# Gated cross-attention with a ternary-weight feed-forward block over eight batches

A Trainium2 kernel in raw Bass, and a series of changes to it. Each change is traced through the code, then its result is given.

Eight batches of four 128-row tiles pass through masked cross-attention and then a feed-forward block, with batch b's feed-forward work interleaved with a later batch's attention. Five instruction lists (SP, ScalarE, Vector, PE, Pool) are traced in Python, and `op` attaches the semaphore waits and the increment of most instructions (entries queued with `plain` carry their own), so semaphore counts order the engines. Twelve weight chunks are summed, rounded, clamped to -1..1 through two `wqn` slots, and transposed by SP into `wg`, `wu` and `wd`. For each feed-forward tile, `gate_up`, `silu` and `hidden` fill `h`; `hid_round` and `hid_cast` quantize it into `hq`; SP transposes it into one of two `hqT` slots; `down` accumulates sixteen chunks into a PSUM bank, and `finish` adds that bank, scaled by `hf`, to the tile and stores it.

## The inputs

The reference program's inputs, by name, type and shape:

~~~text
x: float32 [8, 512, 512]
ctx_2048: float32 [8, 1601, 512]
mask_BxS2_bk0: bool [8, 1601]
g_xattn: float32 [1]
g_ffn: float32 [1]
L0_ffn_w_gate: float32 [2048, 512]
L0_ffn_w_up: float32 [2048, 512]
L0_ffn_w_down: float32 [512, 2048]
~~~

## The kernel

This version passes the check below. Parts that the changes do not touch are left out, as marked.

~~~python
from contextlib import ExitStack
import concourse.bass as bass
from concourse import mybir
F32 = mybir.dt.float32
F32R = mybir.dt.float32r
BF16 = mybir.dt.bfloat16
I32 = mybir.dt.int32
U8 = mybir.dt.uint8
ALU = mybir.AluOpType
ACT = mybir.ActivationFunctionType
AX = mybir.AxisListType
NB = 8
NT = 4
T = NB * NT
D = 512
DC = D // 128
M = 1601
NS = 13
HEAD = M - 12 * 128
I = 2048
EPS = 1e-5
SCALE = float(D) ** -0.5
NEG = 1e30
MAGIC = 12582912.0
GUESS = 1597463007.0
RING = 16
KR = 4
NW = 7
ROUND_POOL = (2, 3, 9, 10)
ABS_DVE = (2, 3, 7)
class Sem:
    def __init__(self, h):
        self.h, self.n = h, 0
class Queues:
    def __init__(self, names):
        self.q = {n: [] for n in names}
        self.open = {n: [] for n in names}
        self.live = {}
    def op(self, eng, fn, waits=(), inc=None, by=1):
        def run(e):
            for s, v in waits:
                if v > 0:
                    e.wait_ge(s.h, v)
            ins = fn(e)
            if inc is not None:
                ins.then_inc(inc.h, by)
        self.q[eng].append(run)
        if inc is not None:
            inc.n += by
    def plain(self, eng, fn):
        self.q[eng].append(fn)
    def begin(self, eng, j):
        def run(e):
            cm = e.If(self.live[eng] > j)
            cm.__enter__()
            self.open[eng].append(cm)
        self.q[eng].append(run)
    def other(self, eng, body):
        def close(e):
            self.open[eng].pop().__exit__(None, None, None)
            cm = e.Else()
            cm.__enter__()
            self.open[eng].append(cm)
        def end(e):
            self.open[eng].pop().__exit__(None, None, None)
        self.q[eng].append(close)
        body()
        self.q[eng].append(end)
def flamingo(nc, x, ctxt, mask, gx, gf, wg_d, wu_d, wd_d, ident_d, lower_d, slots_d, rows_d, out):
# ... lines 70 to 72 left out
    with ExitStack() as ctx:
        def sb(name, shape, dt):
            return ctx.enter_context(nc.sbuf_tensor(name, shape, dt))
        def sem(name):
            return Sem(ctx.enter_context(nc.semaphore(name)))
# ... lines 78 to 80 left out
        S = sb("S", [128, NS, 512], F32)
# ... lines 82 to 132 left out
        P = ctx.enter_context(nc.psum_tensor("P", [128, 8, 512], F32))
        with ExitStack() as part:
            scr = part.enter_context(nc.sbuf_tensor("scr", [128, 2048], F32))
            stw = part.enter_context(nc.sbuf_tensor("stw", [128, 2, 2048], F32))
            junk = part.enter_context(nc.sbuf_tensor("junk", [128, 2048], BF16))
            stq = part.enter_context(nc.sbuf_tensor("stq", [128, 2048], F32))
        with ExitStack() as part:
            pp = part.enter_context(nc.sbuf_tensor("pp", [128, 4, 512], F32R))
            wd = part.enter_context(nc.sbuf_tensor("wd", [128, 16, D], BF16))
            hqT = part.enter_context(nc.sbuf_tensor("hqT", [128, 2, 16, 128], BF16))
            hq = part.enter_context(nc.sbuf_tensor("hq", [128, 2048], BF16))
# ... lines 144 to 148 left out
        EM = scr[:, 0:(NB - 1) * NS * NS]
# ... lines 150 to 153 left out
        O = [0, 2, 1, 3]
        ST, TB, SUM, DB = [5, 7], 6, 7, 6
        QT, KTB = [5, 7], [4, 3]
        c_in, c_mk0, c_mk, c_g = sem("c_in"), sem("c_mk0"), sem("c_mk"), sem("c_g")
        c_one = sem("c_one")
        c_v, c_pe = sem("c_v"), sem("c_pe")
        c_tab, c_row, c_tg = sem("c_tab"), sem("c_row"), sem("c_tg")
        s_x = [sem(f"s_x{b}") for b in range(NB)]
        s_wl = [sem(f"s_wl{c}") for c in range(NW)]
        s_ab, s_ad, s_ws, s_wa, s_wr, s_wp, s_wm, s_wq, s_vw = (
            sem(n) for n in ("s_ab", "s_ad", "s_ws", "s_wa", "s_wr", "s_wp", "s_wm", "s_wq", "s_vw"))
        s_wt = [[sem(f"s_wt{m}{r}") for r in range(2)] for m in range(3)]
        s_st_, s_pn, s_rs = sem("s_st_"), sem("s_pn"), sem("s_rs")
        s_xn = sem("s_xn")
        s_kt, s_h, s_l = sem("s_kt"), sem("s_h"), sem("s_l")
        s_k1 = [sem(f"s_k1_{j}") for j in range(NS)]
        s_k2 = [sem(f"s_k2_{j}") for j in range(NS)]
        s_qk, s_ss, s_tt, s_mx = (sem(n) for n in ("s_qk", "s_ss", "s_tt", "s_mx"))
        s_bx, s_dg, s_bm = sem("s_bx"), sem("s_dg"), sem("s_bm")
        s_kc, s_kn, s_sub, s_ex, s_pc, s_p, s_pv = (
            sem(n) for n in ("s_kc", "s_kn", "s_sub", "s_ex", "s_pc", "s_p", "s_pv"))
        s_fi, s_fin, s_tk = sem("s_fi"), sem("s_fin"), sem("s_tk")
        s_a0, s_ac, s_su, s_pt = sem("s_a0"), sem("s_ac"), sem("s_su"), sem("s_pt")
        b_v, b_xn, b_xi, b_xr, b_xq = (sem(n) for n in ("b_v", "b_xn", "b_xi", "b_xr", "b_xq"))
        b_xt = [sem(f"b_xt{i}") for i in range(2)]
        b_g, b_u, b_sg, b_hh, b_hp, b_hm, b_hr, b_hq = (
            sem(n) for n in ("b_g", "b_u", "b_sg", "b_hh", "b_hp", "b_hm", "b_hr", "b_hq"))
        b_ht = [sem(f"b_ht{i}") for i in range(2)]
        b_hz = sem("b_hz")
        b_d, b_y = sem("b_d"), sem("b_y")
        s_out = [sem(f"s_out{b}") for b in range(NB)]
        Q = Queues(["sp", "act", "dve", "pe", "pool"])
        op = Q.op
        def tile(i):
            return xr[:, i % RING, :]
        def load_x(b):
            waits = [(s_wq, 9)] if b == 2 else [(s_wq, 12)] if b == 3 else [(s_out[b - 4], 16 * NT)] if b >= 4 else []
            s = NT * b % RING
            op("sp", lambda e: e.dma_start(xr[:, s:s + NT, :], x_t[b]), waits=waits, inc=s_x[b], by=16)
        op("sp", lambda e: e.dma_start(ident[:, :], ident_d), inc=c_in, by=16)
        load_x(0)
# ... lines 195 to 197 left out
        places = [stw[:, 0], xr[:, 8:12, :].rearrange("p t d -> p (t d)"), h[:, 1], stq[:, :],
                  xr[:, 12:16, :].rearrange("p t d -> p (t d)"), stw[:, 1], h[:, 0]]
        def stage(k):
            return places[k % NW]
        def load_chunk(k):
            m, c = divmod(k, 4)
            dst = stage(k)
            if m < 2:
                w = (wg_d, wu_d)[m][512 * c:512 * c + 512, :].rearrange("(t p) d -> p t d", p=128)
                dst = dst.rearrange("p (t d) -> p t d", t=4)
            else:
                w = wd_d[128 * c:128 * c + 128, :]
            op("sp", lambda e: e.dma_start(dst, w), waits=[(s_wq, k - NW + 1)], inc=s_wl[k % NW], by=16)
        for k in range(5):
            load_chunk(k)
# ... lines 213 to 216 left out
        op("act", lambda e: e.dma_start(mk[0:96, :],
                                        mask[:, HEAD:M].rearrange("b (c m) -> b c m", m=128)),
           waits=[(c_mk0, 1)], inc=c_mk, by=16)
        op("act", lambda e: e.dma_start(mk[96:104, 0:HEAD], mask[:, 0:HEAD]), inc=c_mk, by=16)
        op("act", lambda e: e.dma_start(g2[:, 0:1], gx.rearrange("(a n) -> a n", a=1)), inc=c_g, by=16)
        op("act", lambda e: e.dma_start(g2[:, 1:2], gf.rearrange("(a n) -> a n", a=1)), inc=c_g, by=16)
        def tables():
            def dv(fn, waits=()):
                op("dve", fn, waits=list(waits) + [(c_v, c_v.n)], inc=c_v)
# ... lines 226 to 240 left out
            dv(lambda e: e.tensor_tensor(pf[:, 0], pf[:, 0], pf[:, 1], ALU.mult))
        def slots(p, lo, hi):
            n = hi - lo
            return (pf[0:p, 0, lo:hi].unsqueeze(2).broadcast_to([p, n, NS, NS]),
                    slotc[0:p, :].unsqueeze(1).unsqueeze(3).broadcast_to([p, n, NS, NS]),
                    EM[0:p, 0:n * NS * NS].rearrange("p (b j c) -> p b j c", b=n, j=NS))
        def rows(lo, hi, waits=()):
            def dv(fn, waits=()):
                op("dve", fn, waits=list(waits) + [(c_v, c_v.n)], inc=c_v)
            place, slot, same = slots(1, lo, hi)
            n, f = hi - lo, rS[0:1, 0:NS * (hi - lo)]
            first = rowc[0:1, NS * lo:NS * hi].rearrange("p (b c) -> p b c", b=n).unsqueeze(2)
            dv(lambda e: e.tensor_tensor(same, place, slot, ALU.is_equal), waits)
            dv(lambda e: e.tensor_tensor(same, same, first.broadcast_to([1, n, NS, NS]), ALU.mult))
            dv(lambda e: e.tensor_reduce(f, same.rearrange("p b j c -> p (b j) c"), AX.X, ALU.add))
            op("dve", lambda e: e.tensor_copy(rI[:, NS * lo:NS * hi], f), waits=[(c_v, c_v.n)], inc=c_row)
        def mask_bias(lo, hi, waits=()):
            def dv(fn, waits=()):
                op("dve", fn, waits=list(waits) + [(c_v, c_v.n)], inc=c_v)
            _, slot, same = slots(128, lo, hi)
            n, used, m = hi - lo, pm[:, 0:NS * (hi - lo)].rearrange("p (b c) -> p b c", b=hi - lo), mS[:, 0:NS * (hi - lo)]
            dv(lambda e: e.tensor_tensor(used, pf[:, 0, lo:hi], mT[:, lo:hi, :], ALU.mult), [(c_row, c_row.n), *waits])
            dv(lambda e: e.tensor_tensor(same, used.unsqueeze(2).broadcast_to([128, n, NS, NS]), slot, ALU.is_equal))
            dv(lambda e: e.tensor_reduce(m, same.rearrange("p b j c -> p (b j) c"), AX.X, ALU.add))
            op("dve", lambda e: e.tensor_scalar(bias[:, NS * lo:NS * hi], m, 1.0, NEG, ALU.subtract, ALU.mult),
               waits=[(c_v, c_v.n)], inc=c_tab)
        def load_live(eng, b):
            def run(e):
                e.wait_ge(c_row.h, 1)
                Q.live[eng] = e.value_load(nI[0:1, b:b + 1], min_val=0, max_val=NS)
            Q.plain(eng, run)
        def fill(eng, sems, count):
            def run(e):
                e.drain().then_inc(sems[0].h, count)
                for s in sems[1:]:
                    e.sem_inc(s.h, count)
            Q.plain(eng, run)
        def stats_tile(i, ready):
            op("dve", lambda e: e.bn_stats(bst[:, i % NT, :], tile(i)),
               waits=ready + ([(s_st_, s_st_.n)] if i % NT == 0 else []), inc=s_st_)
        def stats_merge(r, lo=0, hi=NT):
            for t in range(lo, hi):
                waits = [(s_st_, s_st_.n)] if t == lo else []
                op("dve", lambda e, t=t: e.bn_aggr(mv[:, r, t, :], bst[:, t, :]),
                   waits=waits + ([(s_rs, s_rs.n)] if t == 0 else []), inc=s_st_)
            return s_st_.n
        def stats_end(r, done, used, lo=0, hi=NT):
            def pn(fn, waits=None, inc=None):
                op("pool", fn, waits=[(s_pn, s_pn.n)] if waits is None else waits, inc=inc or s_pn)
            v, y, a = (nw[:, u, lo:hi] for u in range(3))
            pn(lambda e: e.tensor_scalar(v, mv[:, r, lo:hi, 1], EPS, None, ALU.add), [(s_st_, done), (s_rs, s_rs.n)] + used)
            pn(lambda e: e.tensor_scalar(y.bitcast(I32), v.bitcast(I32), -0.5, GUESS, ALU.mult, ALU.add))
            for it in range(3):
                pn(lambda e: e.tensor_tensor(a, y, y, ALU.mult))
                pn(lambda e: e.tensor_tensor(a, a, v, ALU.mult))
                pn(lambda e: e.tensor_scalar(a, a, -0.5, 1.5, ALU.mult, ALU.add))
                if it < 2:
                    pn(lambda e: e.tensor_tensor(y, y, a, ALU.mult))
                else:
                    pn(lambda e: e.tensor_tensor(rst[:, r, lo:hi], y, a, ALU.mult))
            pn(lambda e: e.tensor_tensor(a, rst[:, r, lo:hi], mv[:, r, lo:hi, 0], ALU.mult))
            pn(lambda e: e.tensor_scalar(nb[:, r, lo:hi], a, -1.0, None, ALU.mult), inc=s_rs)
            return s_rs.n
        ln1, ln2 = {}, {}
        merged = {}
        def stats1(b, t, end=True):
            stats_tile(NT * b + t, [(s_x[b], 16)])
            if t == NT - 1:
                merged[b] = stats_merge(0)
                if end:
                    stats1_end(b)
        def stats1_end(b):
            ln1[b] = stats_end(0, merged[b], [(s_xn, s_xn.n)])
        def stats2(b, t, parts=(NT,)):
            stats_tile(NT * b + t, [(s_fin, NT * b + t + 1)])
            if t + 1 in parts:
                r, lo = 1 + b % 2, max([p for p in parts if p <= t], default=0)
                n = stats_end(r, stats_merge(r, lo, t + 1), [(b_xn, NT * (b - 1))], lo, t + 1)
                ln2.update({(b, u): n for u in range(lo, t + 1)})
        def summed(k):
            return (s_ad, ABS_DVE.index(k) + 1) if k in ABS_DVE else (s_ab, k + 1 - sum(d < k for d in ABS_DVE))
        def weight_abs(k):
            ready = [(s_wl[k % NW], 16 * (k // NW + 1))]
            if k in ABS_DVE:
                op("dve", lambda e: e.tensor_reduce(wacc[:, k:k + 1], stage(k), AX.X, ALU.add,
                                                    apply_absolute_value=True), waits=ready, inc=s_ad)
            else:
                op("act", lambda e: e.activation(junk[:, :], stage(k), ACT.Abs, accum_out=wacc[:, k:k + 1]),
                   waits=ready + [(s_ab, s_ab.n)], inc=s_ab)
        def weight_scale(m):
            op("dve", lambda e: e.tensor_reduce(wsum[:, m:m + 1], wacc[:, 4 * m:4 * m + 4], AX.X, ALU.add),
               waits=[summed(4 * m + c) for c in range(4)], inc=s_ws)
            op("pool", lambda e: e.partition_all_reduce(wtot[:, m:m + 1], wsum[:, m:m + 1], 128,
                                                        bass.bass_isa.ReduceOp.add),
               waits=[(s_ws, m + 1)], inc=s_wa)
        def weight_steps(m):
            op("dve", lambda e: e.tensor_scalar(ws[:, m:m + 1], wtot[:, m:m + 1], 2.0 ** -20, EPS, ALU.mult, ALU.add),
               waits=[(s_wa, m + 1)], inc=s_vw)
            op("dve", lambda e: e.reciprocal(winv[:, m:m + 1], ws[:, m:m + 1]), waits=[(s_vw, s_vw.n)], inc=s_vw)
            if m == 2:
                op("dve", lambda e: e.tensor_scalar(ws[:, 2:3], ws[:, 2:3], tg[:, 1:2], None, ALU.mult),
                   waits=[(c_tg, 1), (s_vw, s_vw.n)], inc=s_vw)
        def turned(k):
            m, c = divmod(k, 4)
            return s_wt[m][c % 2], 16 * (c // 2 + 1)
        def all_turned(m):
            return [turned(4 * m + 2), turned(4 * m + 3)]
        def rounded(k):
            return (s_wp, ROUND_POOL.index(k) + 1) if k in ROUND_POOL else (s_wr, k + 1 - sum(d < k for d in ROUND_POOL))
        def weight_round(k):
            waits = [(s_vw, 2 * (k // 4) + 2), (c_one, 3), summed(k)]
            step = winv[:, k // 4:k // 4 + 1]
            if k in ROUND_POOL:
                op("pool", lambda e: e.tensor_scalar(stage(k), stage(k), step, MAGIC, ALU.mult, ALU.add), waits=waits, inc=s_wp)
            else:
                op("act", lambda e: e.activation(stage(k), stage(k), ACT.Identity, bias=magic[:, 0:1], scale=step),
                   waits=waits, inc=s_wr)
        def weight_quant(k):
            m, c = divmod(k, 4)
            w = wqn[:, k % 2, :]
            op("dve", lambda e: e.tensor_scalar(w, stage(k), MAGIC, -1.0, ALU.subtract, ALU.max),
               waits=[rounded(k)] + ([turned(k - 2)] if k >= 2 else []), inc=s_wm)
            op("dve", lambda e: e.tensor_scalar(w, w, 1.0, None, ALU.min), waits=[(s_wm, k + 1)], inc=s_wq)
            if m < 2:
                dst = (wg, wu)[m][:, 4 * c:4 * c + 4].rearrange("p t c i -> p (t c) i")
            else:
                dst = wd[:, :, 128 * c:128 * c + 128]
            op("sp", lambda e: e.dma_start_transpose(dst, w), waits=[(s_wq, k + 1)], inc=turned(k)[0], by=16)
            if k + NW < 10:
                load_chunk(k + NW)
        def turn_blocks(src, bank, waits):
            def tr(e):
                for c in range(DC):
                    ins = e.transpose(P[:, bank, 128 * c:128 * c + 128], src[:, 128 * c:128 * c + 128], ident[:, :])
                return ins
            op("pe", tr, waits=waits + [(c_in, 64)], inc=s_kt)
        def split_high(bank, dst_h, waits):
            ps = P[:, bank, :].rearrange("p (c n) -> p c n", c=DC)
            op("act", lambda e: e.activation(dst_h, ps, ACT.Copy), waits=[(s_kt, s_h.n + 1)] + waits, inc=s_h)
        def split_low(bank, dst_h, dst_l):
            ps = P[:, bank, :].rearrange("p (c n) -> p c n", c=DC)
            op("dve", lambda e: e.tensor_tensor(dst_l, ps, dst_h.bitcast(F32), ALU.subtract),
               waits=[(s_h, s_l.n + 1)], inc=s_l)
        def query_norm(b, t):
            op("act", lambda e: e.activation(xa[:, :], tile(NT * b + t), ACT.Identity, bias=nb[:, 0, t:t + 1],
                                             scale=rst[:, 0, t:t + 1]),
               waits=[(s_rs, ln1[b]), (s_kt, s_kt.n)], inc=s_xn)
        def query_turn(b, t, fi=0):
            turn_blocks(xa[:, :], QT[t % 2], [(s_xn, s_xn.n), (s_l, s_kt.n - 1 if t else s_kt.n), (s_ss, NS * b),
                                              (s_fi, fi)])
        def query_high(b, t):
            split_high(QT[t % 2], xTh[:, :, 128 * t:128 * t + 128], [(s_qk, NS * b)])
        def query_low(b, t):
            split_low(QT[t % 2], xTh[:, :, 128 * t:128 * t + 128], xTl[:, :, 128 * t:128 * t + 128])
        def fill_loads(sems, b, j, high):
            def run(e):
                for s in sems[j:high]:
                    if b:
                        e.wait_ge(s.h, 16 * b)
                    e.sem_inc(s.h, 16)
            Q.plain("sp", run)
        def load_rows(b, j, waits, s):
            def run(e):
                e.wait_ge(c_row.h, 2 if b else 1)
                for w, v in waits:
                    if v > 0:
                        e.wait_ge(w.h, v)
                row = e.value_load(rI[0:1, NS * b + j:NS * b + j + 1], min_val=0, max_val=NB * M - 128)
                e.dma_start(kr[:, j % KR, :], ctx_rows[bass.ds(row, 128), :]).then_inc(s.h, 16)
            Q.plain("sp", run)
        def loads(b, low, high, waits, sems):
            load_live("sp", b)
            def one(j):
                load_rows(b, j, waits(j), sems[j])
            def tail(eng, j):
                if j < high:
                    fill_loads(sems, b, j, high)
            if low == 0:
                one(0)
            nest(["sp"], one, tail, max(low, 1), high)
# ... lines 421 to 431 left out
        def scores(b):
            n0 = NS * b
            at = {}
            def room(j):
                return [(s_kt, at["k"] + j - KR + 1) if j >= KR else (s_kn, n0)]
            def turn(j):
                if j == 0:
                    at["k"] = s_kt.n
                waits = [(s_k1[j], 16 * (b + 1)), (s_l, at["k"] + j - 1 if j >= 2 else turned_before[0]), (b_y, NT * (b - 2))]
                if j == 1:
                    waits.append((b_hh, b_hh.n))
                turn_blocks(kr[:, j % KR, :], KTB[j % 2], waits)
            def parts(j):
                split_high(KTB[j % 2], kTh[:, j % 2], [(s_qk, n0 + j - 1) if j >= 2 else (s_pv, n0)])
                split_low(KTB[j % 2], kTh[:, j % 2], kTl[:, j % 2])
            def qk(j):
                base = at["k"]
                def run(e):
                    k = 0
                    for c in range(DC):
                        for kk, xx in ((kTh, xTh), (kTh, xTl), (kTl, xTh)):
                            ins = e.matmul(P[:, ST[j % 2], :], kk[:, j % 2, c, :], xx[:, c, :],
                                           start=(k == 0), stop=(k == 3 * DC - 1))
                            k += 1
                    return ins
                op("pe", run, waits=[(s_l, base + j + 1), (s_ss, n0 + max(j - 1, 0)), (s_fi, s_fi.n)], inc=s_qk)
            def store(j):
                op("act", lambda e: e.activation(S[:, j, :], P[:, ST[j % 2], :], ACT.Identity,
                                                 bias=bias[:, n0 + j:n0 + j + 1], scale=SCALE),
                   waits=[(s_qk, n0 + j + 1), (s_p, n0), (s_ac, n0), (c_tab, min(b + 1, 3))], inc=s_ss)
            def peak(j):
                if j == 0:
                    op("dve", lambda e: e.tensor_copy(mrun[:, :], S[:, 0, :]),
                       waits=[(s_ss, n0 + 1), (s_tt, b)], inc=s_mx)
                else:
                    op("dve", lambda e: e.tensor_tensor(mrun[:, :], mrun[:, :], S[:, j, :], ALU.max),
                       waits=[(s_ss, n0 + j + 1), (s_mx, n0 + j)], inc=s_mx)
# ... lines 469 to 480 left out
            def body(j):
                turn(j)
                parts(j)
                qk(j - 1)
                store(j - 1)
                peak(j - 1)
            def others():
                loads(b, KR, NS, room, s_k1)
                engines = ("pe", "act", "dve")
                for e_ in engines:
                    load_live(e_, b)
                nest(engines, body, tail)
                s_kt.n = s_h.n = s_l.n = turned_before[0] = at["k"] + NS
                for s in (s_qk, s_ss, s_mx):
                    s.n = n0 + NS
            return lambda: loads(b, 0, KR, room, s_k1), lambda: turn(0), lambda: parts(0), others
        def peaks(b):
            def tr(e):
                for t in range(NT):
                    ins = e.transpose(P[:, TB, 128 * t:128 * t + 128], mrun[:, 128 * t:128 * t + 128], ident[:, :])
                return ins
            op("pe", tr, waits=[(s_mx, NS * (b + 1)), (s_sub, NS * b), (b_y, b_d.n)], inc=s_tt)
        def peaks_find(b):
            op("dve", lambda e: e.tensor_reduce(bmx[:, :], P[:, TB, :].rearrange("p (t m) -> p t m", t=NT),
                                                AX.X, ALU.max), waits=[(s_tt, b + 1), (s_dg, b)], inc=s_bx)
            op("pool", lambda e: e.tensor_tensor(dg[:, :, :], ident[:, :].unsqueeze(1).broadcast_to([128, NT, 128]),
                                                 bmx[:, :].unsqueeze(2).broadcast_to([128, NT, 128]), ALU.mult),
               waits=[(s_bx, b + 1), (s_bm, b), (c_in, 64)], inc=s_dg)
        def peaks_spread(b):
            op("pe", lambda e: e.matmul(P[:, TB, :], ones[:, :], dg[:, :, :].rearrange("p t n -> p (t n)"),
                                        start=True, stop=True),
               waits=[(s_dg, b + 1), (c_one, 1)], inc=s_bm)
        def values(b):
            n0 = NS * b
            seen = s_kt.n
            def room(j):
                return [(s_kn, n0 + j - KR + 1) if j >= KR else (s_kt, seen)]
            def keys(j):
                op("act", lambda e: e.activation(kh[:, j % 2, :], kr[:, j % KR, :], ACT.Copy),
                   waits=[(s_k2[j], 16 * (b + 1)), (s_pv, n0 + j - 1) if j >= 2 else (s_qk, n0 + NS)], inc=s_kc)
                op("pool", lambda e: e.tensor_tensor(kl[:, j % 2, :], kr[:, j % KR, :], kh[:, j % 2, :].bitcast(F32),
                                                     ALU.subtract),
                   waits=[(s_kc, n0 + j + 1)], inc=s_kn)
            def sub(j):
                op("dve", lambda e: e.tensor_tensor(S[:, j, :], S[:, j, :], P[:, TB, :], ALU.subtract),
                   waits=[(s_bm, b + 1), (s_ss, n0 + j + 1)], inc=s_sub)
            def exp(j):
                op("act", lambda e: e.activation(S[:, j, :], S[:, j, :], ACT.Exp),
                   waits=[(s_sub, n0 + j + 1)], inc=s_ex)
            def total(j):
                op("pool", lambda e: e.tensor_tensor(acc[:, :], acc[:, :], S[:, j, :], ALU.add),
                   waits=[(s_ex, n0 + j + 1), (s_ac, n0 + j), (s_a0, b + 1)], inc=s_ac)
            def parts(j):
                op("dve", lambda e: e.tensor_copy(ph[:, j % 2, :], S[:, j, :]),
                   waits=[(s_ex, n0 + j + 1), (s_pv, n0 + max(j - 1, 0)), (c_tab, min(b + 1, 3))], inc=s_pc)
                op("dve", lambda e: e.tensor_tensor(pl[:, j % 2, :], S[:, j, :], ph[:, j % 2, :].bitcast(F32),
                                                    ALU.subtract),
                   waits=[(s_pc, n0 + j + 1)], inc=s_p)
            def sums(j):
                def run(e):
                    for t in range(NT):
                        ins = e.matmul(P[:, SUM, 2 * t:2 * t + 2], acc[:, 128 * t:128 * t + 128], ones[:, 0:2],
                                       start=True, stop=True)
                    return ins
                op("pe", run, waits=[(s_ac, n0 + j + 1), (s_ss, n0 + NS), (c_one, 1)], inc=s_su)
            def pv(j, last=False):
                n = b_hh.n
                free = [(b_hh, n - 1), (b_hh, n - 1), (b_sg, n), (b_hh, n)] if n and j == 0 else [None] * NT
                for t in range(NT):
                    def run(e, t=t):
                        a, z = ph[:, j % 2, 128 * t:128 * t + 128], pl[:, j % 2, 128 * t:128 * t + 128]
                        for k, (w, v) in enumerate(((a, kh), (a, kl), (z, kh))):
                            ins = e.matmul(P[:, O[t], :], w, v[:, j % 2, :], start=(j == 0 and k == 0), stop=(k == 2),
                                           skip_group_check=True)
                        return ins
                    waits = [free[t]] if free[t] else []
                    if t == 0:
                        waits += [(s_p, n0 + j + 1), (s_kn, n0 + j + 1), (s_fin, NT * b), (s_ss, n0 + NS), (c_tg, 1), (s_l, s_l.n)]
                    if last and t == 2:
                        sums(j)
                    op("pe", run, waits=waits, inc=s_pt if last and t < NT - 1 else s_pv if t == NT - 1 else None)
            def tail(eng, j):
                sems = {"dve": [s_sub, s_pc, s_p], "act": [s_kc, s_ex], "pool": [s_kn, s_ac], "pe": [s_pv]}
                if eng == "pe":
                    pv(j - 1, True)
                if j < NS:
                    fill(eng, sems[eng], NS - j)
            def body(j):
                keys(j)
                sub(j)
                exp(j)
                total(j)
                parts(j)
                pv(j - 1)
            def others():
                loads(b, KR, NS, room, s_k2)
                engines = ("pool", "dve", "act", "pe")
                for e_ in engines:
                    load_live(e_, b)
                nest(engines, body, tail)
                for s in (s_sub, s_pc, s_p, s_ex, s_kc, s_kn, s_ac, s_pv):
                    s.n = n0 + NS
                s_su.n, s_pt.n = b + 1, (NT - 1) * (b + 1)
            def clear():
                op("pool", lambda e: e.memset(acc[:, :], 0.0), waits=[(s_su, b), (s_ac, n0)], inc=s_a0)
            def first():
                exp(0)
                total(0)
            return (lambda: loads(b, 0, KR, room, s_k2), lambda: (clear(), keys(0)), lambda: sub(0), first,
                    lambda: parts(0), others)
        def silu_table(b):
            op("act", lambda e: e.activation(tick[:, :], ones[:, 0:1], ACT.Silu), waits=[(s_tk, b)], inc=s_tk)
        def readout_scale(b):
            op("dve", lambda e: e.reciprocal(fo[:, 0, :], P[:, SUM, 0:2 * NT].rearrange("p (t a) -> p t a", a=2)[:, :, 0]),
               waits=[(s_su, b + 1), (s_fin, NT * b)], inc=s_fi)
            op("dve", lambda e: e.tensor_scalar(fo[:, 1, :], fo[:, 0, :], vld[:, b:b + 1], None, ALU.mult),
               waits=[(s_fi, s_fi.n)], inc=s_fi)
        def readout_tile(b, t):
            op("dve", lambda e: e.scalar_tensor_tensor(
                tile(NT * b + t), P[:, O[t], :], fo[:, 1, t:t + 1], tile(NT * b + t), ALU.mult, ALU.add),
               waits=[(s_fi, 2 * b + 2), (s_pv, NS * (b + 1)) if t == NT - 1 else (s_pt, (NT - 1) * b + t + 1)],
               inc=s_fin)
        def pre_norm(i):
            b, t = divmod(i, NT)
            r = 1 + b % 2
            op("act", lambda e: e.activation(xn[:, i % 2, :], tile(i), ACT.Identity, bias=nb[:, r, t:t + 1],
                                             scale=rst[:, r, t:t + 1]),
               waits=[(s_rs, ln2[b, t]), (b_xq, i - 1)], inc=b_xn)
        def pre_max(i):
            op("dve", lambda e: e.tensor_reduce(am[:, i:i + 1], xn[:, i % 2, :], AX.X, ALU.max,
                                                apply_absolute_value=True),
               waits=[(b_xn, i + 1)], inc=b_v)
            op("dve", lambda e: e.tensor_scalar(xs[:, i:i + 1], am[:, i:i + 1], 1.0 / 127.0, EPS, ALU.mult, ALU.add),
               waits=[(b_v, b_v.n)], inc=b_v)
            op("dve", lambda e: e.reciprocal(xi[:, i:i + 1], xs[:, i:i + 1]), waits=[(b_v, b_v.n)], inc=b_xi)
            op("dve", lambda e: e.tensor_scalar(sg_[:, i, :], ws[:, 0:2], xs[:, i:i + 1], None, ALU.mult),
               waits=[(s_vw, s_vw.n)], inc=b_xi)
        def pre_round(i):
            op("act", lambda e: e.activation(xn[:, i % 2, :], xn[:, i % 2, :], ACT.Identity, bias=magic[:, 0:1],
                                             scale=xi[:, i:i + 1]),
               waits=[(b_xi, 2 * i + 2), (c_one, 3)], inc=b_xr)
        def pre_cast(i):
            op("dve", lambda e: e.tensor_scalar(xq[:, :], xn[:, i % 2, :], MAGIC, None, ALU.subtract),
               waits=[(b_xr, i + 1)] + ([(b_xt[(i - 1) % 2], 16 * ((i - 1) // 2 + 1))] if i else []), inc=b_xq)
            op("sp", lambda e: e.dma_start_transpose(xqT[:, i % 2], xq[:, :]),
               waits=[(b_xq, i + 1), (b_u, 4 * (i - 1))], inc=b_xt[i % 2], by=16)
        def gate_up(i, q, fin=0, split=0):
            n = 4 * i + q
            for w, bank, s, m in ((wg, n % 2, b_g, 0), (wu, 2 + n % 2, b_u, 1)):
                def run(e, w=w, bank=bank):
                    for c in range(DC):
                        ins = e.matmul(P[:, bank, :], xqT[:, i % 2, c, :], w[:, 4 * q:4 * q + 4, c, :],
                                       start=(c == 0), stop=(c == DC - 1))
                    return ins
                waits = [(b_xt[i % 2], 16 * (i // 2 + 1)), (s_fin, fin and fin + 2 * q + m + 1), (s_l, split)] + (all_turned(m) if i else [turned(4 * m + q)])
                waits.append((b_sg, n - 1) if m == 0 else (b_hh, n - 1))
                op("pe", run, waits=waits, inc=s)
        def silu(i, q):
            n = 4 * i + q
            op("act", lambda e: e.activation(sg[:, n % 2, :], P[:, n % 2, :], ACT.Silu, scale=sg_[:, i, 0:1]),
               waits=[(b_g, n + 1), (b_hh, n - 1), (b_xi, 2 * i + 2)], inc=b_sg)
        def hidden(i, q):
            n = 4 * i + q
            op("dve", lambda e: e.scalar_tensor_tensor(h[:, i % 2, 512 * q:512 * q + 512], P[:, 2 + n % 2, :],
                                                       sg_[:, i, 1:2], sg[:, n % 2, :], ALU.mult, ALU.mult),
               waits=[(b_u, n + 1), (b_sg, n + 1), (b_hq, 2 * (i - 1)), (s_wq, 10 if i else 7)], inc=b_hh)
        def hid_max(i, q):
            op("dve", lambda e: e.tensor_reduce(hp[:, i, q:q + 1], h[:, i % 2, 512 * q:512 * q + 512], AX.X, ALU.max,
                                                apply_absolute_value=True),
               waits=[(b_hh, 4 * i + q + 1)], inc=b_hp)
        def hid_scale(i):
            op("dve", lambda e: e.tensor_reduce(hm[:, i:i + 1], hp[:, i, :], AX.X, ALU.max),
               waits=[(b_hp, 4 * i + 4)], inc=b_hm)
            op("dve", lambda e: e.tensor_scalar(hs[:, i:i + 1], hm[:, i:i + 1], 1.0 / 127.0, EPS, ALU.mult, ALU.add),
               waits=[(b_hm, b_hm.n)], inc=b_hm)
            op("dve", lambda e: e.reciprocal(hi[:, i:i + 1], hs[:, i:i + 1]), waits=[(b_hm, b_hm.n)], inc=b_hm)
            op("dve", lambda e: e.tensor_scalar(hf[:, i:i + 1], hs[:, i:i + 1], ws[:, 2:3], None, ALU.mult), inc=b_hm)
        def hid_round(i, a):
            v = h[:, i % 2, 1024 * a:1024 * a + 1024]
            op("act", lambda e: e.activation(v, v, ACT.Identity, bias=magic[:, 0:1], scale=hi[:, i:i + 1]),
               waits=[(b_hm, 4 * i + 4), (c_one, 3)], inc=b_hr)
        def hid_cast(i, a, eng="act"):
            dst, src = hq[:, 1024 * a:1024 * a + 1024], h[:, i % 2, 1024 * a:1024 * a + 1024]
            op(eng, (lambda e: e.activation(dst, src, ACT.Identity, bias=magic[:, 1:2])) if eng == "act" else
               (lambda e: e.tensor_scalar(dst, src, MAGIC, None, ALU.subtract)),
               waits=[(b_hr, 2 * i + a + 1), (s_wq, 11)] + ([(b_ht[(i - 1) % 2], 16 * ((i - 1) // 2 + 1))] if i else []), inc=b_hq)
            if a == 1 or i == T - 1:
                n = slice(8 * a if i == T - 1 else 0, 8 * a + 8)
                op("sp", lambda e: e.dma_start_transpose(hqT[:, i % 2, n], hq[:, 128 * n.start:128 * n.stop]),
                   waits=[(b_hq, 2 * i + a + 1), (b_d, i - 1), summed(11)], inc=b_hz if n.start else b_ht[i % 2], by=16)
        def bank(i):
            return KTB[0] if i % NT == NT - 1 and i // NT + 2 < NB else DB
        def down(i):
            def run(e):
                for c in range(16):
                    if c == 8 and i == T - 1:
                        e.wait_ge(b_hz.h, 16)
                    ins = e.matmul(P[:, bank(i), :], hqT[:, i % 2, c, :], wd[:, c, :], start=(c == 0), stop=(c == 15))
                return ins
            op("pe", run, waits=[(b_ht[i % 2], 16 * (i // 2 + 1)), (b_y, i if bank(i) == bank(i - 1) else i - 1), (s_l, s_l.n) if bank(i) == KTB[0] else (s_sub, s_sub.n)] + all_turned(2), inc=b_d)
        def finish(i):
            op("dve", lambda e: e.scalar_tensor_tensor(tile(i), P[:, bank(i), :], hf[:, i:i + 1], tile(i), ALU.mult, ALU.add),
               waits=[(b_d, i + 1)], inc=b_y)
            op("sp", lambda e: e.dma_start(out_t[i], tile(i)), waits=[(b_y, i + 1)], inc=s_out[i // NT], by=16)
        for t in range(NT):
            stats1(0, t)
# ... lines 687 to 714 left out
        weight_steps(0)
        k_turn()
        k_parts()
        mask_bias(0, 1)
        for k in (2, 3):
            weight_round(k)
        for k in (0, 1):
            weight_round(k)
            weight_quant(k)
        weight_abs(4)
        k_others()
        v_load, v_keys, v_sub, v_exp, v_parts, v_others = values(0)
        v_load()
        peaks(0)
        weight_abs(5)
        peaks_find(0)
        peaks_spread(0)
        weight_abs(6)
        weight_abs(7)
        weight_scale(1)
        v_keys()
        v_sub()
        v_exp()
        v_parts()
        weight_steps(1)
        weight_round(4)
        weight_quant(2)
        v_others()
        silu_table(0)
        for k in (5, 6, 7):
            weight_round(k)
        weight_quant(3)
        load_chunk(10)
        readout_scale(0)
        for t in range(NT):
            readout_tile(0, t)
            if t == 0:
                stats2(0, 0, (1, NT))
        for t in range(1, NT):
            stats2(0, t, (1, NT))
        weight_abs(8)
        weight_quant(4)
        pre_norm(0)
        pre_max(0)
        pre_round(0)
        pre_cast(0)
        load_chunk(11)
        weight_abs(9)
        pre_norm(1)
        weight_quant(5)
        for t in range(NT):
            stats1(1, t)
        weight_quant(6)
        rows(1, NB, [(s_pv, NS)])
        weight_quant(7)
        query_norm(1, 0)
        weight_abs(10)
        k_load, k_turn, k_parts, k_others = scores(1)
        k_load()
        due = {}
        for i in range(T + 2):
            g, t = divmod(i, NT)
# ... lines 777 to 781 left out
            for q in range(4):
# ... lines 783 to 817 left out
                    query_high(c, u)
                    query_norm(c, u + 1)
                if (i, q) == (1, 0):
                    weight_round(11)
                if att and (t, q) == (1, 3):
                    v_exp()
                    hid_round(i - 1, 1)
                    v_parts()
                elif 1 <= i <= T and not (att and t == 1 and q):
                    if i < T:
                        (hid_round if q < 2 else hid_cast)(i - 1, q % 2)
                    elif q % 2:
                        hid_round(i - 1, q // 2)
                        hid_cast(i - 1, q // 2, "dve")
                if live:
                    hidden(i, q)
                if i == 0:
                    query_low(1, q)
                if (i, q) == (0, 2):
                    weight_scale(2)
                if (i, q) == (0, 3):
                    weight_steps(2)
                if (i, q) == (2, 0):
                    weight_quant(11)
                    load_x(3)
                if att and (t, q) == (1, 0):
                    peaks_find(b)
                    hid_max(i - 1, 3)
# ... lines 846 to 891 left out
            if att and t == 1:
                if g:
                    hid_cast(i - 1, 1, "dve")
                v_others()
                if not g:
                    stats1_end(c)
                elif more:
                    query_norm(c, 0)
                    query_turn(c, 0)
                silu_table(b)
                if not g:
                    weight_quant(10)
                readout_scale(b)
                for u in range(NT):
                    readout_tile(b, u)
                if not g:
                    hid_cast(0, 0, "dve")
                    hid_cast(0, 1, "dve")
            if live:
                if att and t == 1:
                    hid_max(i, 2)
                if not (att and t == 0):
                    hid_max(i, 3)
                    hid_scale(i)
# ... lines 916 to 927 left out
        def end(e):
            for s in s_out:
                e.wait_ge(s.h, 16 * NT)
        Q.plain("sp", end)
        block = ctx.enter_context(nc.Block())
        def play(name):
            def run(e):
                for f in Q.q[name]:
                    f(e)
            return run
# ... lines 938 to 942 left out
def kernel(x, ctx_2048, mask_BxS2_bk0, g_xattn, g_ffn, L0_ffn_w_gate, L0_ffn_w_up, L0_ffn_w_down):
# ... lines 944 to 954 left out
    arrays = {
# ... lines 956 to 959 left out
        "in_slots": np.tile(np.arange(1, NS + 1, dtype=np.float32), (128, 1)),
# ... lines 961 to 963 left out
    args = [nc.dram_tensor(k, a.shape, mybir.dt.from_np(a.dtype), kind="ExternalInput").ap() for k, a in arrays.items()]
    out = nc.dram_tensor("out_0", (NB, 512, D), F32, kind="ExternalOutput").ap()
# ... lines 966 to 968 left out
~~~

## The check

Each version is built for the chip and then run in the instruction-level simulator with its race detector on. The run must end, and the outputs must be finite and agree with the reference within bounds. A version can fail by a data race (a PSUM bank conflict among them), a semaphore race, a deadlock, NaN or inf, wrong values, a read of memory that it has not written, or a refusal by the build. The simulator fills memory that was never written with NaN and refuses most reads of bytes that still belong to an earlier tile.

## Change 1, to the kernel above

~~~diff
--- before.py
+++ after.py
@@ -27,6 +27,7 @@
 KR = 4
 NW = 7
 ROUND_POOL = (2, 3, 9, 10)
+QUANT_POOL = (2, 3)
 ABS_DVE = (2, 3, 7)
 class Sem:
     def __init__(self, h):
@@ -160,8 +161,8 @@
         c_tab, c_row, c_tg = sem("c_tab"), sem("c_row"), sem("c_tg")
         s_x = [sem(f"s_x{b}") for b in range(NB)]
         s_wl = [sem(f"s_wl{c}") for c in range(NW)]
-        s_ab, s_ad, s_ws, s_wa, s_wr, s_wp, s_wm, s_wq, s_vw = (
-            sem(n) for n in ("s_ab", "s_ad", "s_ws", "s_wa", "s_wr", "s_wp", "s_wm", "s_wq", "s_vw"))
+        s_ab, s_ad, s_ws, s_wa, s_wr, s_wp, s_wx, s_wm, s_wq, s_vw = (
+            sem(n) for n in ("s_ab", "s_ad", "s_ws", "s_wa", "s_wr", "s_wp", "s_wx", "s_wm", "s_wq", "s_vw"))
         s_wt = [[sem(f"s_wt{m}{r}") for r in range(2)] for m in range(3)]
         s_st_, s_pn, s_rs = sem("s_st_"), sem("s_pn"), sem("s_rs")
         s_xn = sem("s_xn")
@@ -358,9 +359,13 @@
         def weight_quant(k):
             m, c = divmod(k, 4)
             w = wqn[:, k % 2, :]
-            op("dve", lambda e: e.tensor_scalar(w, stage(k), MAGIC, -1.0, ALU.subtract, ALU.max),
-               waits=[rounded(k)] + ([turned(k - 2)] if k >= 2 else []), inc=s_wm)
-            op("dve", lambda e: e.tensor_scalar(w, w, 1.0, None, ALU.min), waits=[(s_wm, k + 1)], inc=s_wq)
+            eng = "pool" if k in QUANT_POOL else "dve"
+            half, n = (s_wx, QUANT_POOL.index(k)) if k in QUANT_POOL else (s_wm, k - sum(d < k for d in QUANT_POOL))
+            waits = [rounded(k)] + ([turned(k - 2)] if k >= 2 else [])
+            if k in (QUANT_POOL[0], QUANT_POOL[-1] + 1):
+                waits.append((s_wq, k))
+            op(eng, lambda e: e.tensor_scalar(w, stage(k), MAGIC, -1.0, ALU.subtract, ALU.max), waits=waits, inc=half)
+            op(eng, lambda e: e.tensor_scalar(w, w, 1.0, None, ALU.min), waits=[(half, n + 1)], inc=s_wq)
             if m < 2:
                 dst = (wg, wu)[m][:, 4 * c:4 * c + 4].rearrange("p t c i -> p (t c) i")
             else:
@@ -669,6 +674,8 @@
                 op("sp", lambda e: e.dma_start_transpose(hqT[:, i % 2, n], hq[:, 128 * n.start:128 * n.stop]),
                    waits=[(b_hq, 2 * i + a + 1), (b_d, i - 1), summed(11)], inc=b_hz if n.start else b_ht[i % 2], by=16)
         def bank(i):
+            if i >= T - 6:
+                return KTB[0] if i % 2 else DB
             return KTB[0] if i % NT == NT - 1 and i // NT + 2 < NB else DB
         def down(i):
             def run(e):
@@ -721,6 +728,8 @@
         for k in (0, 1):
             weight_round(k)
             weight_quant(k)
+        for k in (2, 3):
+            weight_quant(k)
         weight_abs(4)
         k_others()
         v_load, v_keys, v_sub, v_exp, v_parts, v_others = values(0)
@@ -738,12 +747,10 @@
         v_parts()
         weight_steps(1)
         weight_round(4)
-        weight_quant(2)
         v_others()
         silu_table(0)
         for k in (5, 6, 7):
             weight_round(k)
-        weight_quant(3)
         load_chunk(10)
         readout_scale(0)
         for t in range(NT):
@@ -754,6 +761,8 @@
             stats2(0, t, (1, NT))
         weight_abs(8)
         weight_quant(4)
+        for t in range(NT):
+            stats1(1, t)
         pre_norm(0)
         pre_max(0)
         pre_round(0)
@@ -762,8 +771,6 @@
         weight_abs(9)
         pre_norm(1)
         weight_quant(5)
-        for t in range(NT):
-            stats1(1, t)
         weight_quant(6)
         rows(1, NB, [(s_pv, NS)])
         weight_quant(7)
@@ -824,7 +831,10 @@
                     hid_round(i - 1, 1)
                     v_parts()
                 elif 1 <= i <= T and not (att and t == 1 and q):
-                    if i < T:
+                    if g == NB - 1:
+                        if q < 2:
+                            hid_round(i - 1, q)
+                    elif i < T:
                         (hid_round if q < 2 else hid_cast)(i - 1, q % 2)
                     elif q % 2:
                         hid_round(i - 1, q // 2)
@@ -833,6 +843,8 @@
                     hidden(i, q)
                 if i == 0:
                     query_low(1, q)
+                if g == NB - 1 and q in (1, 2):
+                    hid_cast(i - 1, q - 1, "dve")
                 if (i, q) == (0, 2):
                     weight_scale(2)
                 if (i, q) == (0, 3):
~~~

The change moves the quantization of weight chunks 2 and 3 to the Pool engine, alternates the last six `down` outputs between two PSUM banks, moves the last group's `hid_cast` calls to Vector, and issues batch 1's `stats1` earlier. Two things are to be checked: whether `s_wq` rises in chunk order across the two engines, and whether each late `down` finds its bank already read.

`weight_quant` queues two steps per chunk, and only the second raises `s_wq`. Chunks 0 and 1 run on Vector and count 1 and 2. Pool's chunk 2 starts with `(s_wq, 2)`, added by `waits.append((s_wq, k))`, so both have finished; chunks 2 and 3 then count 3 and 4 in Pool's FIFO queue. Vector's chunk 4 starts with `(s_wq, 4)` and counts 5. The first steps stay apart: Pool alone raises `s_wx`, Vector alone raises `s_wm`, and `n + 1` counts each engine's own chunks. Every `(s_wq, k + 1)` on SP therefore stands for chunk `k`.

`T - 6` is 26, so tiles 26, 28 and 30 use bank 6 and tiles 27, 29 and 31 use bank 4. `down(26)` follows tile 25 in bank 6 and waits for `b_y` 26, set by `finish(25)`. The others wait for `i - 1`: `down(27)` for 26, past `finish(23)`, the earlier output in bank 4; `down(28)` for 27, set by `finish(26)`; `down(31)` for 30, set by `finish(29)`. `(s_l, s_l.n)` and `(s_sub, s_sub.n)` cover attention's reads of banks 4 and 6 queued before. Each bank has been read. The casts moved to Vector keep `b_hq` in order, since each waits on `b_ht` for the transpose of the tile before.

Verdict: it passes the check.

Result: the version passed the check.

## Change 2, on top of change 1

~~~diff
--- before.py
+++ after.py
@@ -161,8 +161,8 @@
         c_tab, c_row, c_tg = sem("c_tab"), sem("c_row"), sem("c_tg")
         s_x = [sem(f"s_x{b}") for b in range(NB)]
         s_wl = [sem(f"s_wl{c}") for c in range(NW)]
-        s_ab, s_ad, s_ws, s_wa, s_wr, s_wp, s_wx, s_wm, s_wq, s_vw = (
-            sem(n) for n in ("s_ab", "s_ad", "s_ws", "s_wa", "s_wr", "s_wp", "s_wx", "s_wm", "s_wq", "s_vw"))
+        s_ab, s_ad, s_ws, s_wa, s_wr, s_wp, s_wm, s_wq, s_vw = (
+            sem(n) for n in ("s_ab", "s_ad", "s_ws", "s_wa", "s_wr", "s_wp", "s_wm", "s_wq", "s_vw"))
         s_wt = [[sem(f"s_wt{m}{r}") for r in range(2)] for m in range(3)]
         s_st_, s_pn, s_rs = sem("s_st_"), sem("s_pn"), sem("s_rs")
         s_xn = sem("s_xn")
@@ -360,12 +360,11 @@
             m, c = divmod(k, 4)
             w = wqn[:, k % 2, :]
             eng = "pool" if k in QUANT_POOL else "dve"
-            half, n = (s_wx, QUANT_POOL.index(k)) if k in QUANT_POOL else (s_wm, k - sum(d < k for d in QUANT_POOL))
             waits = [rounded(k)] + ([turned(k - 2)] if k >= 2 else [])
-            if k in (QUANT_POOL[0], QUANT_POOL[-1] + 1):
+            if k == QUANT_POOL[-1] + 1:
                 waits.append((s_wq, k))
-            op(eng, lambda e: e.tensor_scalar(w, stage(k), MAGIC, -1.0, ALU.subtract, ALU.max), waits=waits, inc=half)
-            op(eng, lambda e: e.tensor_scalar(w, w, 1.0, None, ALU.min), waits=[(half, n + 1)], inc=s_wq)
+            op(eng, lambda e: e.tensor_scalar(w, stage(k), MAGIC, -1.0, ALU.subtract, ALU.max), waits=waits, inc=s_wm)
+            op(eng, lambda e: e.tensor_scalar(w, w, 1.0, None, ALU.min), waits=[(s_wm, k + 1)], inc=s_wq)
             if m < 2:
                 dst = (wg, wu)[m][:, 4 * c:4 * c + 4].rearrange("p t c i -> p (t c) i")
             else:
~~~

The change drops `s_wx`, lets the Vector and Pool halves of `weight_quant` both count on `s_wm`, and removes chunk 2's wait on `s_wq`. Two things are to be checked: whether each value awaited on `s_wm` and `s_wq` is reached only through the chunk it stands for, and whether chunk 4 on Vector starts after Pool has finished chunk 3.

The first step of every chunk, on either engine, now raises `s_wm`, and the second step waits for `(s_wm, k + 1)`. Vector's chunk 1 waits for 2, meant as the first steps of chunks 0 and 1. Pool's chunk 2 starts on `rounded(2)`, which Pool itself raised, and on `turned(0)`, whose transpose waited for `(s_wq, 1)`. So chunk 2 follows chunk 0, and no wait places it after chunk 1.

While Vector's first step of chunk 1 is in flight, `s_wm` is 1, and Pool's first step can make it 2. Vector's second step can then read `w` before it is fully written; the Trainium skill ("VectorE: DVE Perf Modes") says Vector's drain does not protect such a read. `s_wq` has a second fault: Pool's chunk 2 can raise it to 2 before chunk 1's clamp. That comes later, because Pool's `s_wm` step precedes its `s_wq` step.

Chunk 4 waits for `(s_wq, 4)`, and later chunks queue behind it on Vector, so chunks 0 to 3 must supply all four counts. That place holds, but the wait for 2 on `s_wm` is ambiguous.

Verdict: it fails with a semaphore race.

Result: the version failed with a semaphore race.

~~~text
SemaphoreRace: Pool (I-6399) increments semaphore 131:s_wm from 2 to 3 and is not ordered after DVE (I-12789)'s wait for it >= 2, which can be met by DVE (I-12787) (incremented it to 2) and also by this update: on hardware the wait may pass after either.
~~~

## Change 3, on top of change 1

~~~diff
--- before.py
+++ after.py
@@ -669,19 +669,14 @@
             op(eng, (lambda e: e.activation(dst, src, ACT.Identity, bias=magic[:, 1:2])) if eng == "act" else
                (lambda e: e.tensor_scalar(dst, src, MAGIC, None, ALU.subtract)),
                waits=[(b_hr, 2 * i + a + 1), (s_wq, 11)] + ([(b_ht[(i - 1) % 2], 16 * ((i - 1) // 2 + 1))] if i else []), inc=b_hq)
-            if a == 1 or i == T - 1:
-                n = slice(8 * a if i == T - 1 else 0, 8 * a + 8)
-                op("sp", lambda e: e.dma_start_transpose(hqT[:, i % 2, n], hq[:, 128 * n.start:128 * n.stop]),
-                   waits=[(b_hq, 2 * i + a + 1), (b_d, i - 1), summed(11)], inc=b_hz if n.start else b_ht[i % 2], by=16)
+            if a == 1:
+                op("sp", lambda e: e.dma_start_transpose(hqT[:, i % 2], hq[:, :]),
+                   waits=[(b_hq, 2 * i + 2), (b_d, i - 1), summed(11)], inc=b_ht[i % 2], by=16)
         def bank(i):
-            if i >= T - 6:
-                return KTB[0] if i % 2 else DB
             return KTB[0] if i % NT == NT - 1 and i // NT + 2 < NB else DB
         def down(i):
             def run(e):
                 for c in range(16):
-                    if c == 8 and i == T - 1:
-                        e.wait_ge(b_hz.h, 16)
                     ins = e.matmul(P[:, bank(i), :], hqT[:, i % 2, c, :], wd[:, c, :], start=(c == 0), stop=(c == 15))
                 return ins
             op("pe", run, waits=[(b_ht[i % 2], 16 * (i // 2 + 1)), (b_y, i if bank(i) == bank(i - 1) else i - 1), (s_l, s_l.n) if bank(i) == KTB[0] else (s_sub, s_sub.n)] + all_turned(2), inc=b_d)
~~~

The change transposes the last tile's `hq` in one DMA instead of two halves, drops the wait on `b_hz` in `down`, and removes the bank alternation for the last six tiles. Two things are to be checked: whether the `b_ht` wait covers all sixteen chunks of `hqT` that `down` reads, and whether the `b_y` wait protects each reused bank in the last tiles.

Only `a == 1` now issues a transpose, from `hq[:, :]` into `hqT[:, i % 2]`, which is all sixteen chunks. For tile 31 it waits for `b_hq` 64, both casts, and for `(b_d, i - 1)` at 30, so `down(29)`, the previous reader of `hqT[:, 1]`, has finished. It is the sixteenth transpose on `b_ht[1]` and takes it from 240 to 256. `down(31)` waits for `16 * (i // 2 + 1)`, also 256, which needs every increment of all sixteen. For a lower tile, the next transpose on the same semaphore belongs to tile `i + 2` and waits for `b_d` of `i + 1`, so it cannot lend counts early. No op raises or awaits `b_hz`.

In `bank`, `i // NT + 2 < NB` fails from tile 24, so tiles 24 to 31 all use `DB`, bank 6. `down(24)` follows tile 23 in bank 4 and waits for `b_y` 23, set by `finish(22)`, the last output read from bank 6. `down(25)` to `down(31)` wait for `b_y` of `i`, set by `finish(i - 1)`. `(s_sub, s_sub.n)` covers Vector's queued reads of that bank as `TB`. Each reuse follows its reader.

Verdict: it passes the check.

Result: the version passed the check.

## Change 4, to the kernel above

~~~diff
--- before.py
+++ after.py
@@ -297,9 +297,9 @@
                 if it < 2:
                     pn(lambda e: e.tensor_tensor(y, y, a, ALU.mult))
                 else:
-                    pn(lambda e: e.tensor_tensor(rst[:, r, lo:hi], y, a, ALU.mult))
-            pn(lambda e: e.tensor_tensor(a, rst[:, r, lo:hi], mv[:, r, lo:hi, 0], ALU.mult))
-            pn(lambda e: e.tensor_scalar(nb[:, r, lo:hi], a, -1.0, None, ALU.mult), inc=s_rs)
+                    pn(lambda e: e.tensor_tensor(rst[:, r, :], y, a, ALU.mult))
+            pn(lambda e: e.tensor_tensor(a, rst[:, r, :], mv[:, r, :, 0], ALU.mult))
+            pn(lambda e: e.tensor_scalar(nb[:, r, :], a, -1.0, None, ALU.mult), inc=s_rs)
             return s_rs.n
         ln1, ln2 = {}, {}
         merged = {}
@@ -311,12 +311,10 @@
                     stats1_end(b)
         def stats1_end(b):
             ln1[b] = stats_end(0, merged[b], [(s_xn, s_xn.n)])
-        def stats2(b, t, parts=(NT,)):
+        def stats2(b, t):
             stats_tile(NT * b + t, [(s_fin, NT * b + t + 1)])
-            if t + 1 in parts:
-                r, lo = 1 + b % 2, max([p for p in parts if p <= t], default=0)
-                n = stats_end(r, stats_merge(r, lo, t + 1), [(b_xn, NT * (b - 1))], lo, t + 1)
-                ln2.update({(b, u): n for u in range(lo, t + 1)})
+            if t == NT - 1:
+                ln2[b] = stats_end(1 + b % 2, stats_merge(1 + b % 2), [(b_xn, NT * (b - 1))])
         def summed(k):
             return (s_ad, ABS_DVE.index(k) + 1) if k in ABS_DVE else (s_ab, k + 1 - sum(d < k for d in ABS_DVE))
         def weight_abs(k):
@@ -590,22 +588,22 @@
                     lambda: parts(0), others)
         def silu_table(b):
             op("act", lambda e: e.activation(tick[:, :], ones[:, 0:1], ACT.Silu), waits=[(s_tk, b)], inc=s_tk)
-        def readout_scale(b):
+        def readout(b):
             op("dve", lambda e: e.reciprocal(fo[:, 0, :], P[:, SUM, 0:2 * NT].rearrange("p (t a) -> p t a", a=2)[:, :, 0]),
                waits=[(s_su, b + 1), (s_fin, NT * b)], inc=s_fi)
             op("dve", lambda e: e.tensor_scalar(fo[:, 1, :], fo[:, 0, :], vld[:, b:b + 1], None, ALU.mult),
                waits=[(s_fi, s_fi.n)], inc=s_fi)
-        def readout_tile(b, t):
-            op("dve", lambda e: e.scalar_tensor_tensor(
-                tile(NT * b + t), P[:, O[t], :], fo[:, 1, t:t + 1], tile(NT * b + t), ALU.mult, ALU.add),
-               waits=[(s_fi, 2 * b + 2), (s_pv, NS * (b + 1)) if t == NT - 1 else (s_pt, (NT - 1) * b + t + 1)],
-               inc=s_fin)
+            for t in range(NT):
+                op("dve", lambda e, t=t: e.scalar_tensor_tensor(
+                    tile(NT * b + t), P[:, O[t], :], fo[:, 1, t:t + 1], tile(NT * b + t), ALU.mult, ALU.add),
+                   waits=[(s_fi, s_fi.n), (s_pv, NS * (b + 1)) if t == NT - 1 else (s_pt, (NT - 1) * b + t + 1)],
+                   inc=s_fin)
         def pre_norm(i):
             b, t = divmod(i, NT)
             r = 1 + b % 2
             op("act", lambda e: e.activation(xn[:, i % 2, :], tile(i), ACT.Identity, bias=nb[:, r, t:t + 1],
                                              scale=rst[:, r, t:t + 1]),
-               waits=[(s_rs, ln2[b, t]), (b_xq, i - 1)], inc=b_xn)
+               waits=[(s_rs, ln2[b]), (b_xq, i - 1)], inc=b_xn)
         def pre_max(i):
             op("dve", lambda e: e.tensor_reduce(am[:, i:i + 1], xn[:, i % 2, :], AX.X, ALU.max,
                                                 apply_absolute_value=True),
@@ -673,8 +671,6 @@
         def down(i):
             def run(e):
                 for c in range(16):
-                    if c == 8 and i == T - 1:
-                        e.wait_ge(b_hz.h, 16)
                     ins = e.matmul(P[:, bank(i), :], hqT[:, i % 2, c, :], wd[:, c, :], start=(c == 0), stop=(c == 15))
                 return ins
             op("pe", run, waits=[(b_ht[i % 2], 16 * (i // 2 + 1)), (b_y, i if bank(i) == bank(i - 1) else i - 1), (s_l, s_l.n) if bank(i) == KTB[0] else (s_sub, s_sub.n)] + all_turned(2), inc=b_d)
@@ -745,26 +741,22 @@
             weight_round(k)
         weight_quant(3)
         load_chunk(10)
-        readout_scale(0)
+        readout(0)
         for t in range(NT):
-            readout_tile(0, t)
-            if t == 0:
-                stats2(0, 0, (1, NT))
-        for t in range(1, NT):
-            stats2(0, t, (1, NT))
-        weight_abs(8)
+            stats2(0, t)
+        for k in (8, 9):
+            weight_abs(k)
         weight_quant(4)
+        for t in range(NT):
+            stats1(1, t)
         pre_norm(0)
         pre_max(0)
         pre_round(0)
         pre_cast(0)
         load_chunk(11)
-        weight_abs(9)
         pre_norm(1)
-        weight_quant(5)
-        for t in range(NT):
-            stats1(1, t)
-        weight_quant(6)
+        for k in (5, 6):
+            weight_quant(k)
         rows(1, NB, [(s_pv, NS)])
         weight_quant(7)
         query_norm(1, 0)
@@ -824,11 +816,7 @@
                     hid_round(i - 1, 1)
                     v_parts()
                 elif 1 <= i <= T and not (att and t == 1 and q):
-                    if i < T:
-                        (hid_round if q < 2 else hid_cast)(i - 1, q % 2)
-                    elif q % 2:
-                        hid_round(i - 1, q // 2)
-                        hid_cast(i - 1, q // 2, "dve")
+                    (hid_round if q < 2 else hid_cast)(i - 1, q % 2)
                 if live:
                     hidden(i, q)
                 if i == 0:
@@ -901,9 +889,7 @@
                 silu_table(b)
                 if not g:
                     weight_quant(10)
-                readout_scale(b)
-                for u in range(NT):
-                    readout_tile(b, u)
+                readout(b)
                 if not g:
                     hid_cast(0, 0, "dve")
                     hid_cast(0, 1, "dve")
~~~

The change computes `stats2` per batch, merges the readout functions into `readout`, reorders weight and statistics steps, gives the last tile the common `hid_cast` schedule, and removes the `b_hz` wait from `down`. Two things are to be checked: whether the full-width `rst` and `nb` writes match their `lo:hi` operands, and whether every `hqT` half has landed before the last `down` reads it.

`stats_end` keeps the defaults `lo=0, hi=NT`, and its two callers, `stats1_end` and `stats2`, pass neither. `v`, `y` and `a` are therefore `nw[:, u, 0:4]`, one column for each `t` from 0 to 3 by which `rst` and `nb` are read. The full-width writes agree with their operands.

`hid_cast` is not changed. For tile 31, `a` 0 gives `slice(0, 8)`, whose transpose raises `b_ht[1]`; `a` 1 gives `slice(8, 16)`, whose `n.start` is 8, so `inc=b_hz if n.start else b_ht[i % 2]` chooses `b_hz`. The diff deletes `e.wait_ge(b_hz.h, 16)`, the wait in `down` for that half. What `down(31)` still awaits is `b_ht[1]` at 256, `b_y` at 31, `s_sub` and `all_turned(2)`.

The fifteen earlier odd tiles give 240 on `b_ht[1]`, and the first half alone brings 256. The second half needs `b_hq` 64, one cast more than the first's 63, so it may not even have been issued. PE runs on from `c` 7 to `c` 8 and reads `hqT[:, 1, 8, :]` with nothing ordering it after the DMA that writes it. Chunks 8 to 15 can still be tile 29's.

Verdict: it fails with a data race.

Result: the version failed with a data race.

~~~text
RaceCondition: Single-core race (core 0)
READ(hqT) without proper synchronization with prior op WRITE(hqT) that updates b_hz to 16, but this READ only waited on b_hz >= 0. The prior op is SDMA packets on HWDGE queue of SP (qSPDynamicHW) engines 0,1,2,3,4,5,6,7,8,9,10,11,12,13,14,15 (#174 on engine 0).
Prior Instruction I-6336 :  SP DmaTransposeAnt wait:S[s_ab]>=9 out=[dt.bfloat16@hqT_set+3072:[[4096, 128], [128, 8], [1, 128]]] in=[dt.bfloat16@hq_set+1024:[[2048, 128], [1, 1024]]] tile_src_rows=16 tile_src_cols=128  update:S[b_hz]+=16
Current Instruction I-30496 :  PE Matmult out=[dt.float32@P_set+3072:[[4096, 128], [1, 512]]] in=[dt.bfloat16@wd_set+4096:[[8192, 128], [1, 512]], dt.bfloat16@hqT_set+3072:[[4096, 128], [1, 128]]] start_tensor_calc=False stop_tensor_calc=False tile_size=(128, 128) tile_position=(0, 0) 
~~~

## Change 5, to the kernel above

~~~diff
--- before.py
+++ after.py
@@ -179,7 +179,6 @@
         b_g, b_u, b_sg, b_hh, b_hp, b_hm, b_hr, b_hq = (
             sem(n) for n in ("b_g", "b_u", "b_sg", "b_hh", "b_hp", "b_hm", "b_hr", "b_hq"))
         b_ht = [sem(f"b_ht{i}") for i in range(2)]
-        b_hz = sem("b_hz")
         b_d, b_y = sem("b_d"), sem("b_y")
         s_out = [sem(f"s_out{b}") for b in range(NB)]
         Q = Queues(["sp", "act", "dve", "pe", "pool"])
@@ -311,12 +310,10 @@
                     stats1_end(b)
         def stats1_end(b):
             ln1[b] = stats_end(0, merged[b], [(s_xn, s_xn.n)])
-        def stats2(b, t, parts=(NT,)):
+        def stats2(b, t):
             stats_tile(NT * b + t, [(s_fin, NT * b + t + 1)])
-            if t + 1 in parts:
-                r, lo = 1 + b % 2, max([p for p in parts if p <= t], default=0)
-                n = stats_end(r, stats_merge(r, lo, t + 1), [(b_xn, NT * (b - 1))], lo, t + 1)
-                ln2.update({(b, u): n for u in range(lo, t + 1)})
+            if t == NT - 1:
+                ln2[b] = stats_end(1 + b % 2, stats_merge(1 + b % 2), [(b_xn, NT * (b - 1))])
         def summed(k):
             return (s_ad, ABS_DVE.index(k) + 1) if k in ABS_DVE else (s_ab, k + 1 - sum(d < k for d in ABS_DVE))
         def weight_abs(k):
@@ -590,22 +587,22 @@
                     lambda: parts(0), others)
         def silu_table(b):
             op("act", lambda e: e.activation(tick[:, :], ones[:, 0:1], ACT.Silu), waits=[(s_tk, b)], inc=s_tk)
-        def readout_scale(b):
+        def readout(b):
             op("dve", lambda e: e.reciprocal(fo[:, 0, :], P[:, SUM, 0:2 * NT].rearrange("p (t a) -> p t a", a=2)[:, :, 0]),
                waits=[(s_su, b + 1), (s_fin, NT * b)], inc=s_fi)
             op("dve", lambda e: e.tensor_scalar(fo[:, 1, :], fo[:, 0, :], vld[:, b:b + 1], None, ALU.mult),
                waits=[(s_fi, s_fi.n)], inc=s_fi)
-        def readout_tile(b, t):
-            op("dve", lambda e: e.scalar_tensor_tensor(
-                tile(NT * b + t), P[:, O[t], :], fo[:, 1, t:t + 1], tile(NT * b + t), ALU.mult, ALU.add),
-               waits=[(s_fi, 2 * b + 2), (s_pv, NS * (b + 1)) if t == NT - 1 else (s_pt, (NT - 1) * b + t + 1)],
-               inc=s_fin)
+            for t in range(NT):
+                op("dve", lambda e, t=t: e.scalar_tensor_tensor(
+                    tile(NT * b + t), P[:, O[t], :], fo[:, 1, t:t + 1], tile(NT * b + t), ALU.mult, ALU.add),
+                   waits=[(s_fi, s_fi.n), (s_pv, NS * (b + 1)) if t == NT - 1 else (s_pt, (NT - 1) * b + t + 1)],
+                   inc=s_fin)
         def pre_norm(i):
             b, t = divmod(i, NT)
             r = 1 + b % 2
             op("act", lambda e: e.activation(xn[:, i % 2, :], tile(i), ACT.Identity, bias=nb[:, r, t:t + 1],
                                              scale=rst[:, r, t:t + 1]),
-               waits=[(s_rs, ln2[b, t]), (b_xq, i - 1)], inc=b_xn)
+               waits=[(s_rs, ln2[b]), (b_xq, i - 1)], inc=b_xn)
         def pre_max(i):
             op("dve", lambda e: e.tensor_reduce(am[:, i:i + 1], xn[:, i % 2, :], AX.X, ALU.max,
                                                 apply_absolute_value=True),
@@ -664,17 +661,14 @@
             op(eng, (lambda e: e.activation(dst, src, ACT.Identity, bias=magic[:, 1:2])) if eng == "act" else
                (lambda e: e.tensor_scalar(dst, src, MAGIC, None, ALU.subtract)),
                waits=[(b_hr, 2 * i + a + 1), (s_wq, 11)] + ([(b_ht[(i - 1) % 2], 16 * ((i - 1) // 2 + 1))] if i else []), inc=b_hq)
-            if a == 1 or i == T - 1:
-                n = slice(8 * a if i == T - 1 else 0, 8 * a + 8)
-                op("sp", lambda e: e.dma_start_transpose(hqT[:, i % 2, n], hq[:, 128 * n.start:128 * n.stop]),
-                   waits=[(b_hq, 2 * i + a + 1), (b_d, i - 1), summed(11)], inc=b_hz if n.start else b_ht[i % 2], by=16)
+            if a == 1:
+                op("sp", lambda e: e.dma_start_transpose(hqT[:, i % 2], hq[:, :]),
+                   waits=[(b_hq, 2 * i + 2), (b_d, i - 1), summed(11)], inc=b_ht[i % 2], by=16)
         def bank(i):
             return KTB[0] if i % NT == NT - 1 and i // NT + 2 < NB else DB
         def down(i):
             def run(e):
                 for c in range(16):
-                    if c == 8 and i == T - 1:
-                        e.wait_ge(b_hz.h, 16)
                     ins = e.matmul(P[:, bank(i), :], hqT[:, i % 2, c, :], wd[:, c, :], start=(c == 0), stop=(c == 15))
                 return ins
             op("pe", run, waits=[(b_ht[i % 2], 16 * (i // 2 + 1)), (b_y, i if bank(i) == bank(i - 1) else i - 1), (s_l, s_l.n) if bank(i) == KTB[0] else (s_sub, s_sub.n)] + all_turned(2), inc=b_d)
@@ -745,26 +739,22 @@
             weight_round(k)
         weight_quant(3)
         load_chunk(10)
-        readout_scale(0)
+        readout(0)
         for t in range(NT):
-            readout_tile(0, t)
-            if t == 0:
-                stats2(0, 0, (1, NT))
-        for t in range(1, NT):
-            stats2(0, t, (1, NT))
-        weight_abs(8)
+            stats2(0, t)
+        for k in (8, 9):
+            weight_abs(k)
         weight_quant(4)
+        for t in range(NT):
+            stats1(1, t)
         pre_norm(0)
         pre_max(0)
         pre_round(0)
         pre_cast(0)
         load_chunk(11)
-        weight_abs(9)
         pre_norm(1)
-        weight_quant(5)
-        for t in range(NT):
-            stats1(1, t)
-        weight_quant(6)
+        for k in (5, 6):
+            weight_quant(k)
         rows(1, NB, [(s_pv, NS)])
         weight_quant(7)
         query_norm(1, 0)
@@ -824,11 +814,7 @@
                     hid_round(i - 1, 1)
                     v_parts()
                 elif 1 <= i <= T and not (att and t == 1 and q):
-                    if i < T:
-                        (hid_round if q < 2 else hid_cast)(i - 1, q % 2)
-                    elif q % 2:
-                        hid_round(i - 1, q // 2)
-                        hid_cast(i - 1, q // 2, "dve")
+                    (hid_round if q < 2 else hid_cast)(i - 1, q % 2)
                 if live:
                     hidden(i, q)
                 if i == 0:
@@ -901,9 +887,7 @@
                 silu_table(b)
                 if not g:
                     weight_quant(10)
-                readout_scale(b)
-                for u in range(NT):
-                    readout_tile(b, u)
+                readout(b)
                 if not g:
                     hid_cast(0, 0, "dve")
                     hid_cast(0, 1, "dve")
~~~

The change computes `stats2` per batch, merges the readout functions into `readout`, reorders weight and statistics steps, and transposes the last tile's `hq` in one DMA without `b_hz`. Two things are to be checked: whether the last `down`'s `b_ht` wait covers all of `hqT`, and whether `ln2[b]` names a count of `s_rs` that covers every tile `pre_norm` reads.

Each tile now has one transpose, issued at `a == 1` from `hq[:, :]` into `hqT[:, i % 2]`, all sixteen chunks. For tile 31 it waits for `b_hq` 64, which counts both casts, and for `(b_d, i - 1)` at 30, past `down(29)`, the previous reader of that slot. The sixteen odd tiles give `b_ht[1]` exactly 256, and `down(31)` waits for `16 * (i // 2 + 1)`, also 256. Every increment must have arrived, so all of `hqT[:, 1]` has landed. No remaining line uses `b_hz`.

`stats2` sets `ln2[b]` at `t` 3, after four `bn_stats`. `stats_merge` queues four `bn_aggr`, and `stats_end` starts on `(s_st_, done)`, the count after the fourth. Its slices `lo:hi` are `0:4`. Pool writes `rst`, then `a`, then `nb`, each waiting for `s_pn`, and only the `nb` step raises `s_rs`. The returned `s_rs.n` is that step's count, and Pool alone raises `s_rs`, so `(s_rs, ln2[b])` covers all four tiles. Slot `1 + b % 2` was last read for batch `b - 2`, and `(b_xn, NT * (b - 1))` waits for those four `pre_norm` reads before `stats_end` rewrites it.

Verdict: it passes the check.

Result: the version passed the check.
